# A change to a kernel

A Trainium2 kernel in raw Bass. Each change is traced through the code before it is run; then its result is given, and at the end why.

## The inputs

From the reference program:

~~~python
kernel_name = 'mk_gnn_resnorm_d1_gnn_r32_4e9b6c'
_drawn_inputs = setup_inputs
def setup_inputs(seed: int=0):
    np.random.seed(seed)
    _w = jnp.asarray
    def _rec_inputs():
        import jax
        import jax.numpy as jnp
        _gk = jax.random.key(seed)
        x = -0.000202 + 1 * jax.random.normal(jax.random.fold_in(_gk, 1), (3125, 128), jnp.float32)
        _s = jax.random.randint(jax.random.fold_in(_gk, 2), (25000,), 0, 3125, jnp.int32)
        _d = jax.random.randint(jax.random.fold_in(_gk, 3), (25000,), 0, 3125, jnp.int32)
        _loop = jnp.arange(3125, dtype=jnp.int32)
        src = jnp.concatenate([_s, _d, _loop])
        dst = jnp.concatenate([_d, _s, _loop])
        _o = jnp.argsort(dst, stable=True)
        src = src[_o]
        dst = dst[_o]
        edge_attr_128 = -8.513e-05 + 0.999844 * jax.random.normal(jax.random.fold_in(_gk, 12), (53125, 128), jnp.float32)
        return (x, src, dst, edge_attr_128)
    x, src, dst, edge_attr_128 = _rec_inputs()
    def _L0_gnn_setup():
        import jax, jax.numpy as jnp
        import numpy as np
        N_NODES = 50000
        N_EDGES = 20000
        EMB = 128
        BN_EPS = 1e-05
        key = jax.random.key(seed)
        ks = jax.random.split(key, 8)
        node_feat = jax.random.normal(ks[0], (N_NODES, EMB), dtype=jnp.float32)
        edge_feat = jax.random.normal(ks[1], (N_EDGES, EMB), dtype=jnp.float32)
        src = jax.random.randint(ks[2], (N_EDGES,), 0, N_NODES, dtype=jnp.int64)
        dst = jax.random.randint(ks[3], (N_EDGES,), 0, N_NODES, dtype=jnp.int64)
        eps = jnp.zeros((1,), dtype=jnp.float32)
        W1 = jax.random.normal(ks[4], (EMB, 2 * EMB), dtype=jnp.float32) * (1.0 / np.sqrt(EMB))
        b1 = jnp.zeros((2 * EMB,), dtype=jnp.float32)
        gamma = jnp.ones((2 * EMB,), dtype=jnp.float32)
        beta = jnp.zeros((2 * EMB,), dtype=jnp.float32)
        W2 = jax.random.normal(ks[5], (2 * EMB, EMB), dtype=jnp.float32) * (1.0 / np.sqrt(2 * EMB))
        b2 = jnp.zeros((EMB,), dtype=jnp.float32)
        return {'node_feat': node_feat, 'edge_feat': edge_feat, 'src': src, 'dst': dst, 'eps': eps, 'W1': W1, 'b1': b1, 'gamma': gamma, 'beta': beta, 'W2': W2, 'b2': b2}
    _L0_gnn_all = _L0_gnn_setup()
    _L0_gnn_in = {k: v for k, v in _L0_gnn_all.items() if k in ('eps', 'W1', 'b1', 'gamma', 'beta', 'W2', 'b2')}
    del _L0_gnn_all
    return {'x': x, 'src': src, 'dst': dst, 'edge_attr_128': edge_attr_128, 'L0_gnn_eps': _L0_gnn_in['eps'], 'L0_gnn_W1': _L0_gnn_in['W1'], 'L0_gnn_b1': _L0_gnn_in['b1'], 'L0_gnn_gamma': _L0_gnn_in['gamma'], 'L0_gnn_beta': _L0_gnn_in['beta'], 'L0_gnn_W2': _L0_gnn_in['W2'], 'L0_gnn_b2': _L0_gnn_in['b2']}
def setup_inputs(seed=0):
    import zlib
    import numpy as np
    out = dict(_drawn_inputs(seed))
    spreads = {'L0_gnn_b1': (0.0, 0.1),
     'L0_gnn_gamma': (1.0, 0.2),
     'L0_gnn_beta': (0.0, 0.1),
     'L0_gnn_b2': (0.0, 0.1)}
    factors = {}
    for name, (base, spread) in spreads.items():
        noise = np.random.default_rng([zlib.crc32(name.encode()), seed]).standard_normal(out[name].shape)
        drawn = base * np.exp(spread * noise) if base else spread * noise
        out[name] = jnp.asarray(drawn.astype(out[name].dtype))
    for name, factor in factors.items():
        out[name] = (out[name] * factor).astype(out[name].dtype)
    return out
~~~

## The kernel

This version passes the check below. Parts that the changes do not touch are left out, as marked.

~~~python
from contextlib import ExitStack
import concourse.bass as bass
from concourse import mybir
ALU = mybir.AluOpType
ACT = mybir.ActivationFunctionType
AX_X = mybir.AxisListType.X
F32 = mybir.dt.float32
F16 = mybir.dt.float16
BF16 = mybir.dt.bfloat16
I32 = mybir.dt.int32
P = 128
BANK = 512
LN_EPS = 1e-5
BN_EPS = 1e-5
ROWS = 2
GROUP = P * ROWS
WIN = 20
WIN_A = 12
FROM_B = 4
WIN_B = WIN - FROM_B
GROUPS_C = 156
BLOCKS_C = (10, 26, 31, 31, 30, 20, 8)
CHUNK = 2
CHUNKS = 4
SLOTS = 7
BATCH = 4
BATCHES = 3
CARRY = 8
RING_K = 6
AHEAD = 3
BANKS_C = 3
ACC = 3
SUMS = 5
BANKS_S = 3
LAG = 2
SETTLE = 2
MARGIN = 36
SPARE = 72
LOADS = 16
PAD = 8192
PARTS = 3
SPREAD = 4
X_RATE = 3
LATE = 14
BATCHES_G = 2
def gnn_layer(nc, x, src, dst, edge, eps, w1, b1, gamma, beta, w2, b2, out):
    N, D = x.shape
    E = src.shape[0]
    H = w1.shape[1]
    HH = H // P
    NT = -(-N // P)
    NL = N - (NT - 1) * P
    NB = -(-N // BANK)
    Q = -(-E // (2 * GROUP))
    QW = 2 * GROUP
    QL = E - (Q - 1) * QW
    QB = 16 * (Q // 16)
    G = 2 * Q
    GL = E - (G - 1) * GROUP
    T = G * ROWS
    GC = GROUPS_C
    NG = G - GC
    QC = GC // 2
    HJ = 2 * ROWS
    F = len(BLOCKS_C)
    ENDS = [sum(BLOCKS_C[:f + 1]) for f in range(F)]
    def nominal(g):
        return g * GROUP * N // E
    STARTS = [0] + [2 * ((nominal(g) - MARGIN) // 2) for g in ENDS[:-1]]
    CNT = 2 * -(-(nominal(GC - 1) + 1 + MARGIN + WIN) // 2)
    SIZES = [hi - lo for lo, hi in zip(STARTS, STARTS[1:] + [CNT])]
    KEYS_A = NT * WIN_A
    KEYS_B = NT * WIN_B
    KEYS = NT * WIN
    def in_window(w):
        return (w + 1) * NG // G > w * NG // G
    C_AT = [w for w in range(G) if not in_window(w)]
    G_AT = [w for w in range(G) if in_window(w)]
    C_OF = {w: m for m, w in enumerate(C_AT)}
    G_OF = {w: n for n, w in enumerate(G_AT)}
    READY = [C_AT[g - 1] + SETTLE for g in ENDS[:-1]] + [G]
    UNITS = NT * PARTS
    def units(w):
        for f in range(F - 1):
            if READY[f] <= w < READY[f + 1]:
                n, i = READY[f + 1] - READY[f], w - READY[f]
                return f, UNITS * i // n, UNITS * (i + 1) // n
        return 0, 0, 0
    EARLY = STARTS[-1] // BANK
    KB = -(-GC // CARRY)
    assert D == P and H == HH * P and 0 < GL and Q <= P and QW - QL <= GL and GC % 2 == 0 and ENDS[-1] == GC
    assert KEYS <= BANK and max(SIZES) <= BANK and C_AT[0] == 0 and G_AT[-1] == G - 1 and GC % CHUNK == 0
    assert NG > SLOTS and 4 * (NB - 1) + 1 == NT
    def width(b):
        return min(BANK, N - b * BANK)
    def rows_of(t):
        return NL if t == NT - 1 else P
    x_main = x[0:(NT - 1) * P, :].rearrange("(t p) d -> p t d", p=P)
    out_v = out[0:(NT - 1) * P, :].rearrange("(t p) d -> p t d", p=P)
    with ExitStack() as ctx:
        def sb(name, shape, dt=F32):
            return ctx.enter_context(nc.sbuf_tensor(name, shape, dt))
        def sem(name):
            return ctx.enter_context(nc.semaphore(name))
        big = sb("big", [P, NT * CNT // 2])
        at = [0]
        def part(n):
            v = big[:, at[0]:at[0] + n]
            at[0] += n
            assert at[0] <= NT * CNT // 2
            return v
        cnt = big[:, :].bitcast(F16).rearrange("p (t n) -> p t n", t=NT)
        hT = part(HH * N).rearrange("p (h n) -> p h n", h=HH)
        oN = part(NT * D).rearrange("p (t d) -> p t d", d=D)
        hit_all = part(NB * BANK).rearrange("p (b n) -> p b n", b=NB)
        msg = part(ROWS * D).rearrange("p (j d) -> p j d", d=D)
        grow = part(ROWS * D).rearrange("p (j d) -> p j d", d=D)
        iota_b = part(BANK)
        zeros = part(P)
        dcol = part(T)
        src_all = part(T).bitcast(I32)
        rl = part(2 * BANK).rearrange("p (a n) -> p a n", a=2)
        bst = part(HH * NB * 6).rearrange("p (h b s) -> p h b s", h=HH, b=NB)
        lst = part(NT * 6).rearrange("p (t s) -> p t s", s=6)
        lag = part(NT * 2).rearrange("p (t s) -> p t s", s=2)
        lsd, lrs, lnb = (part(NT) for _ in range(3))
        at[0] = 0
        relq, keyq, loq, srcf, dstf = (part(QW)[0:Q, :] for _ in range(5))
        hiq = part(QW)[0:Q, :].bitcast(I32)
        carryq, nextq = (part(GROUP)[0:QC, :] for _ in range(2))
        xN = sb("xN", [P, NT, D])
        xp = sb("xp", [P, NT, PARTS, D], BF16)
        aggT = sb("aggT", [P, N + WIN])
        w1_sb = sb("w1_sb", [P, H])
        w2_sb = sb("w2_sb", [P, HH, D])
        col = sb("col", [P, 3, HH])
        row = sb("row", [1, D + 1])
        ones = sb("ones", [P, P])
        ident = sb("ident", [P, P])
        iota_w = sb("iota_w", [P, BATCH * ROWS, WIN])
        iota_k = sb("iota_k", [P, KEYS_B + FROM_B], F16)
        iota_c = sb("iota_c", [P, CARRY, NT])
        pads = sb("pads", [P, ROWS])
        b2e = sb("b2e", [P, D + 1])
        rows = sb("rows", [P, 2, QW + 2])
        dstq = rows[0:Q, 0, 0:QW + 1].bitcast(I32)
        srcq = rows[0:Q, 1, 0:QW].bitcast(I32)
        xr = rows[:, :, 0:QW].rearrange("p a (t d) -> p a t d", d=D)
        firsts = sb("firsts", [1, G], I32)
        most = sb("most", [Q, HJ])
        least = sb("least", [Q, HJ])
        top = sb("top", [Q, HJ])
        bottom = sb("bottom", [Q, HJ])
        gap = sb("gap", [Q, 2])
        spot = sb("spot", [Q, 2])
        away = sb("away", [Q, 2])
        TESTS = 20
        over = sb("over", [Q, TESTS + 2])
        wide = sb("wide", [P, 1], I32)
        rel = sb("rel", [P, T])
        key = sb("key", [P, GC * ROWS, 2], F16)
        lo = sb("lo", [P, GC * ROWS, 2], F16)
        carry = sb("carry", [P, GC])
        srci = sb("srci", [P, NG * ROWS], I32)
        idx = sb("idx", [P, ROWS], I32)
        ebuf = sb("ebuf", [P, CHUNKS, CHUNK, ROWS * D])
        egat = sb("egat", [P, SLOTS, ROWS * D])
        hit_c = sb("hit_c", [P, BATCHES, BATCH * ROWS, WIN])
        hit_g = sb("hit_g", [P, BATCHES_G, BATCH * ROWS, WIN])
        hit_k = sb("hit_k", [P, RING_K, KEYS_A + KEYS_B], F16)
        hit_l = sb("hit_l", [P, RING_K, ROWS, P], F16)
        hit_n = sb("hit_n", [P, 2, CARRY, NT], F16)
        tick = sb("tick", [P, 2])
        bag = sb("bag", [P, HH, 2])
        sd = sb("sd", [P, HH])
        rsd = sb("rsd", [P, HH])
        scl = sb("scl", [P, HH])
        ms = sb("ms", [P, HH])
        sft = sb("sft", [P, HH])
        epsc = sb("epsc", [P, 2])
        warm = sb("warm", [1, 1])
        ps = ctx.enter_context(nc.psum_tensor("ps", [P, 8, BANK], F32))
        dst_loaded = sem("dst_loaded")
        src_loaded = sem("src_loaded")
        firsts_loaded = sem("firsts_loaded")
        x_loaded = sem("x_loaded")
        x_padded = sem("x_padded")
        row_loaded = sem("row_loaded")
        weights_loaded = sem("weights_loaded")
        tail_loaded = sem("tail_loaded")
        constants_made = sem("constants_made")
        ident_made = sem("ident_made")
        bounds_made = sem("bounds_made")
        rel_rows_made = sem("rel_rows_made")
        key_rows_made = sem("key_rows_made")
        carry_rows_made = sem("carry_rows_made")
        place_rows_made = sem("place_rows_made")
        src_rows_made = sem("src_rows_made")
        tests_made = sem("tests_made")
        worst_found = sem("worst_found")
        worst_shared = sem("worst_shared")
        rel_turned = sem("rel_turned")
        src_turned = sem("src_turned")
        lo_turned = sem("lo_turned")
        key_turned = sem("key_turned")
        carry_turned = sem("carry_turned")
        slots_made = sem("slots_made")
        lo_made = sem("lo_made")
        b2_shared = sem("b2_shared")
        b2_ready = sem("b2_ready")
        path_known = sem("path_known")
        x_turned = sem("x_turned")
        x_scaled = sem("x_scaled")
        x_rest_made = sem("x_rest_made")
        x_first_made = sem("x_first_made")
        x_middle_made = sem("x_middle_made")
        x_last_made = sem("x_last_made")
        x_b2_added = sem("x_b2_added")
        spare_zeroed = sem("spare_zeroed")
        chunk_hits_made = sem("chunk_hits_made")
        slot_hits_made = sem("slot_hits_made")
        key_hits_made = sem("key_hits_made")
        carry_hits_made = sem("carry_hits_made")
        window_summed = sem("window_summed")
        window_added = sem("window_added")
        counts_made = sem("counts_made")
        counts_stored = sem("counts_stored")
        sums_complete = sem("sums_complete")
        block_multiplied = sem("block_multiplied")
        block_added = sem("block_added")
        gen_rows_made = sem("gen_rows_made")
        gen_sources_made = sem("gen_sources_made")
        gen_rows_turned = sem("gen_rows_turned")
        gen_columns_made = sem("gen_columns_made")
        gen_iota_made = sem("gen_iota_made")
        gen_zeros_made = sem("gen_zeros_made")
        gen_edges_loaded = sem("gen_edges_loaded")
        gather_released = sem("gather_released")
        gen_rows_gathered = sem("gen_rows_gathered")
        gen_indices_staged = sem("gen_indices_staged")
        gen_messages_made = sem("gen_messages_made")
        gen_hits_made = sem("gen_hits_made")
        gen_products_made = sem("gen_products_made")
        hidden_made = sem("hidden_made")
        hidden_stored = sem("hidden_stored")
        hidden_stats_made = sem("hidden_stats_made")
        hidden_moments_made = sem("hidden_moments_made")
        deviation_made = sem("deviation_made")
        scale_steps = sem("scale_steps")
        table_warmed = sem("table_warmed")
        relu_half0_made = sem("relu_half0_made")
        half1_scaled = sem("half1_scaled")
        relu_half1_made = sem("relu_half1_made")
        rows_made = sem("rows_made")
        row_stats_made = sem("row_stats_made")
        row_moments_made = sem("row_moments_made")
        row_deviations_made = sem("row_deviations_made")
        row_inverses_made = sem("row_inverses_made")
        row_shifts_made = sem("row_shifts_made")
        rows_normalised = sem("rows_normalised")
        rows_written = sem("rows_written")
        slot_gathered = [sem(f"slot_gathered{k}") for k in range(SLOTS)]
        chunk_loaded = [sem(f"chunk_loaded{a}") for a in range(CHUNKS)]
        slot_loaded = [sem(f"slot_loaded{k}") for k in range(SLOTS)]
        def upper(v):
            return v.bitcast(BF16).rearrange("p t (d two) -> p t d two", two=2)[:, :, :, 1]
        block = ctx.enter_context(nc.Block())
        edge_g = edge[0:(G - 1) * GROUP, :].rearrange("(g p j) d -> p g (j d)", p=P, j=ROWS)
        tail_r = GL // ROWS
        tail_v = edge[(G - 1) * GROUP:(G - 1) * GROUP + tail_r * ROWS, :].rearrange("(p j) d -> p (j d)", j=ROWS)
        tail_1 = edge[E - 1:E, :]
        k_tail = (NG - 1) % SLOTS
        def pieces(b):
            return 4 * b, min(4 * b + 4, NT)
        def columns_of(g):
            return max(0, nominal(g) - MARGIN) // BANK, min(N - 1, nominal(g) + MARGIN + WIN) // BANK
        early_g = columns_of(GC)[0]
        X_ORDER = [0] + [b for i in range(NB) for b in (early_g + i, 1 + i) if (b < NB if b >= early_g else b == 1 + i)]
        X_ORDER = list(dict.fromkeys(X_ORDER))
        X_TILES = [(i, t) for i, b in enumerate(X_ORDER) for t in range(*pieces(b))]
        @block.sync
        def _(sp):
            sp.dma_start(dstq[0:QB, 0:QW], dst[0:QB * QW].rearrange("(q c) -> q c", c=QW)).then_inc(dst_loaded, 16)
            sp.dma_start(dstq[QB:Q - 1, 0:QW],
                         dst[QB * QW:(Q - 1) * QW].rearrange("(q c) -> q c", c=QW)).then_inc(dst_loaded, 16)
            sp.dma_start(dstq[Q - 1:Q, 0:QL], dst[(Q - 1) * QW:E].unsqueeze(0)).then_inc(dst_loaded, 16)
            sp.dma_start(dstq[Q - 1:Q, QL:QW], dst[E - (QW - QL):E].unsqueeze(0)).then_inc(dst_loaded, 16)
            sp.dma_start(xN[:, 0:NT - 1, :], x_main).then_inc(x_loaded, 16)
            sp.wait_ge(x_padded, 1)
            sp.dma_start(xN[0:NL, NT - 1, :], x[(NT - 1) * P:N, :]).then_inc(x_loaded, 16)
            def chunk(c):
                sp.dma_start(ebuf[:, c % CHUNKS, :, :],
                             edge_g[:, c * CHUNK:(c + 1) * CHUNK, :]).then_inc(chunk_loaded[c % CHUNKS], 16)
            def slot(n):
                k = n % SLOTS
                if n < NG - 1:
                    sp.dma_start(egat[:, k, :], edge_g[:, GC + n, :]).then_inc(slot_loaded[k], 16)
                else:
                    sp.dma_start(egat[tail_r:tail_r + 1, k, 0:D], tail_1).then_inc(tail_loaded, 16)
                    sp.dma_start(egat[0:tail_r, k, :], tail_v).then_inc(tail_loaded, 16)
                    sp.wait_ge(tail_loaded, 32)
                    sp.sem_inc(slot_loaded[k], 16)
            for n in range(SLOTS):
                slot(n)
                if n < CHUNKS:
                    chunk(n)
            sp.wait_ge(path_known, 1)
            flag = sp.value_load(wide[0:1, 0:1], min_val=0, max_val=1)
            with sp.If(flag != 0):
                def group(g):
                    sp.dma_start(ebuf[:, 0, 0, :], edge_g[:, g, :]).then_inc(gen_edges_loaded, 16)
                for a in range(CHUNKS):
                    sp.wait_ge(chunk_loaded[a], 16)
                for k in range(SLOTS):
                    sp.wait_ge(slot_loaded[k], 16)
                group(0)
                with sp.Fori(1, G - 1) as g:
                    sp.wait_ge(gen_messages_made, g * 2)
                    group(g)
                sp.wait_ge(gen_messages_made, (G - 1) * 2)
                sp.dma_start(ebuf[tail_r:tail_r + 1, 0, 0, 0:D], tail_1).then_inc(tail_loaded, 16)
                sp.wait_ge(tail_loaded, 16)
                sp.dma_start(ebuf[0:tail_r, 0, 0, :], tail_v).then_inc(gen_edges_loaded, 16)
            with sp.Else():
                for w in range(G):
                    if w in G_OF:
                        if G_OF[w] + SLOTS < NG:
                            sp.wait_ge(window_summed, w + 1)
                            slot(G_OF[w] + SLOTS)
                    elif C_OF[w] % CHUNK == CHUNK - 1 and C_OF[w] // CHUNK + CHUNKS < GC // CHUNK:
                        sp.wait_ge(window_summed, w + 1)
                        chunk(C_OF[w] // CHUNK + CHUNKS)
            for b in range(NB):
                t0, t1 = pieces(b)
                sp.wait_ge(rows_normalised, t1)
                if t1 < NT:
                    sp.dma_start(out_v[:, t0:t1, :], oN[:, t0:t1, :]).then_inc(rows_written, 16)
                else:
                    sp.dma_start(out[(NT - 1) * P:N, :], oN[0:NL, NT - 1, :]).then_inc(rows_written, 16)
            sp.wait_ge(rows_written, 16 * NB)
        @block.gpsimd
        def _(pool):
            nc.gpsimd.memset(xN[:, NT - 1, :], 0.0).then_inc(x_padded, 1)
            nc.gpsimd.iota(ident[:, :], [[1, P]], base=0, channel_multiplier=-1,
                           allow_small_or_imprecise_dtypes=True).then_inc(constants_made, 1)
            nc.gpsimd.memset(ones[:, :], 1.0).then_inc(constants_made, 1)
            nc.gpsimd.iota(spot[:, :], [[1, 2]], base=0, channel_multiplier=2,
                           allow_small_or_imprecise_dtypes=True).then_inc(constants_made, 1)
            nc.gpsimd.iota(pads[:, :], [[1, ROWS]], base=0, channel_multiplier=ROWS,
                           allow_small_or_imprecise_dtypes=True).then_inc(constants_made, 1)
            nc.gpsimd.iota(iota_w[:, :, :], [[0, BATCH * ROWS], [1, WIN]], base=0, channel_multiplier=0,
                           allow_small_or_imprecise_dtypes=True).then_inc(constants_made, 1)
            nc.gpsimd.iota(iota_k[:, :], [[1, KEYS_B + FROM_B]], base=0, channel_multiplier=0,
                           allow_small_or_imprecise_dtypes=True).then_inc(constants_made, 1)
            nc.gpsimd.iota(iota_c[:, :, :], [[0, CARRY], [1, NT]], base=1, channel_multiplier=0,
                           allow_small_or_imprecise_dtypes=True).then_inc(constants_made, 1)
            pool.wait_ge(path_known, 1)
            flag = pool.value_load(wide[0:1, 0:1], min_val=0, max_val=1)
            def gather(to, ix, op=ALU.bypass):
                pool.sem_inc(gather_released, 1)
                return nc.gpsimd.indirect_dma_start(to, None, x[:, :], bass.IndirectOffsetOnAxis(ap=ix, axis=0),
                                                    compute_op=op)
            with pool.If(flag != 0):
                nc.gpsimd.iota(iota_b, [[1, BANK]], base=0, channel_multiplier=0,
                               allow_small_or_imprecise_dtypes=True).then_inc(gen_iota_made, 1)
                pool.wait_ge(gen_sources_made, 1)
                with pool.Fori(0, G) as g:
                    pool.wait_ge(gen_messages_made, g * 2)
                    nc.gpsimd.tensor_copy(idx[:, 0:ROWS],
                                          src_all[:, bass.ds(g * ROWS, ROWS)]).then_inc(gen_indices_staged, 1)
                    pool.wait_ge(gen_indices_staged, g + 1)
                    for j in range(ROWS):
                        gather(grow[:, j, :], idx[:, j:j + 1]).then_inc(gen_rows_gathered, 16)
                    pool.wait_ge(gen_rows_gathered, g * 32 + 32)
            with pool.Else():
                for n in range(NG):
                    k = n % SLOTS
                    pool.wait_ge(slot_loaded[k], 16 * (n // SLOTS) + 16)
                    for j in range(ROWS):
                        m = n * ROWS + j
                        gather(egat[:, k, j * D:(j + 1) * D], srci[:, m:m + 1], ALU.add).then_inc(slot_gathered[k], 16)
                pool.wait_ge(x_rest_made, NB)
                pool.wait_ge(x_first_made, NB)
            pool.wait_ge(x_turned, NB)
            pool.wait_ge(b2_ready, 2)
            nc.gpsimd.tensor_tensor(xN[:, :, :], xN[:, :, :], b2e[:, 0:D].unsqueeze(1).to_broadcast([P, NT, D]),
                                    ALU.add).then_inc(x_b2_added, 1)
        @block.scalar
        def _(act):
            act.dma_start(srcq[0:QB, :], src[0:QB * QW].rearrange("(q c) -> q c", c=QW)).then_inc(src_loaded, 16)
            act.dma_start(srcq[QB:Q - 1, :],
                          src[QB * QW:(Q - 1) * QW].rearrange("(q c) -> q c", c=QW)).then_inc(src_loaded, 16)
            act.dma_start(srcq[Q - 1:Q, 0:QL], src[(Q - 1) * QW:E].unsqueeze(0)).then_inc(src_loaded, 16)
            act.dma_start(srcq[Q - 1:Q, QL:QW], src[E - (QW - QL):E].unsqueeze(0)).then_inc(src_loaded, 16)
            nexts = dst[QW:Q * QW - QW].rearrange("(q c) -> q c", c=QW)[:, 0:1]
            act.dma_start(dstq[0:Q - 2, QW:QW + 1], nexts, allow_slow_non_contiguous=True).then_inc(dst_loaded, 16)
            act.dma_start(row[0:1, 0:D], b2.unsqueeze(0)).then_inc(row_loaded, 16)
            act.dma_start(row[0:1, D:D + 1], eps.unsqueeze(0)).then_inc(row_loaded, 16)
            act.dma_start(firsts[0:1, 0:G - 1], dst[0:(G - 1) * GROUP].rearrange("(a g c) -> a g c", a=1, c=GROUP)[:, :, 0],
                          allow_slow_non_contiguous=True).then_inc(firsts_loaded, 16)
            act.dma_start(firsts[0:1, G - 1:G], dst[(G - 1) * GROUP:(G - 1) * GROUP + 1].unsqueeze(0)
                          ).then_inc(firsts_loaded, 16)
            act.dma_start(w1_sb[:, :], w1).then_inc(weights_loaded, 16)
            act.dma_start(w2_sb[:, :, :], w2.rearrange("(h p) d -> p h d", p=P)).then_inc(weights_loaded, 16)
            for k, v in enumerate((b1, gamma, beta)):
                act.dma_start(col[:, k, :], v.rearrange("(h p) -> p h", p=P),
                              allow_slow_non_contiguous=True).then_inc(weights_loaded, 16)
            act.wait_ge(constants_made, 2)
            nc.scalar.activation(warm[0:1, 0:1], ones[0:1, 0:1], ACT.Sqrt).then_inc(table_warmed, 1)
            act.wait_ge(src_loaded, 64)
            nc.scalar.activation(srcf, srcq, ACT.Copy).then_inc(src_rows_made, 1)
            act.wait_ge(lo_turned, 1)
            lo_v = lo[:, :, :].rearrange("p (q k) two -> p q k two", k=HJ)
            for a in range(2):
                last = nc.scalar.activation(lo_v[:, :, :, a], ps[:, 4, 0:T].rearrange("p (k q) -> p q k", q=Q)[:, 0:QC, :], ACT.Copy)
            last.then_inc(lo_made, 1)
            def scale_x(i):
                b = X_ORDER[i]
                act.wait_ge(x_turned, i + 1)
                nc.scalar.activation(aggT[:, b * BANK:b * BANK + width(b)], ps[:, ACC + i % 2, 0:width(b)], ACT.Copy,
                                     scale=b2e[:, D:D + 1]).then_inc(x_scaled, 1)
            act.wait_ge(b2_ready, 2)
            act.wait_ge(path_known, 1)
            flag = act.value_load(wide[0:1, 0:1], min_val=0, max_val=1)
            with act.If(flag != 0):
                for i in range(NB):
                    scale_x(i)
            with act.Else():
                act.wait_ge(firsts_loaded, 32)
                for m in range(GC):
                    if m % LOADS == 0:
                        regs = [act.alloc_register(f"first_act{m + i}") for i in range(LOADS)]
                        act.load(regs, firsts[0:1, m:m + LOADS])
                        lows = [nc.snap(r, donate=True, min_val=0, max_val=CNT - WIN) for r in regs]
                    act.wait_ge(counts_made, m + 1)
                    if m == GC - LATE:
                        act.wait_ge(spare_zeroed, 1)
                    if m > 0:
                        act.wait_ge(counts_stored, m)
                    nc.scalar.activation(cnt[:, :, bass.ds(lows[m % LOADS], WIN)],
                                         ps[:, m % BANKS_C, 0:KEYS].rearrange("p (t n) -> p t n", n=WIN),
                                         ACT.Copy).then_inc(counts_stored, 1)
                    if m < NB:
                        scale_x(m)
                    if m % SPREAD == 2 and m // SPREAD < NB:
                        b = m // SPREAD
                        t0, t1 = pieces(b)
                        nc.scalar.activation(xp[:, t0:t1, 0, :], upper(xN[:, t0:t1, :]), ACT.Copy).then_inc(x_first_made, 1)
                        act.wait_ge(x_rest_made, b + 1)
                        nc.scalar.activation(xp[:, t0:t1, 1, :], upper(xr[:, b % 2, 0:t1 - t0, :]),
                                             ACT.Copy).then_inc(x_middle_made, 1)
            act.wait_ge(weights_loaded, 80)
            for n in range(NB * HH):
                b, h = n // HH, n % HH
                act.wait_ge(hidden_made, n + 1)
                nc.scalar.activation(hT[:, h, b * BANK:b * BANK + width(b)], ps[:, n % BANKS_C, 0:width(b)],
                                     ACT.Identity, bias=col[:, 0, h:h + 1]).then_inc(hidden_stored, 1)
            act.wait_ge(hidden_moments_made, HH)
            nc.scalar.activation(sd[:, :], bag[:, :, 1], ACT.Sqrt, bias=epsc[:, 0:1]).then_inc(deviation_made, 1)
            act.wait_ge(scale_steps, 4)
            for b in range(NB):
                hb = hT[:, 0, b * BANK:b * BANK + width(b)]
                nc.scalar.activation(hb, hb, ACT.Relu, scale=scl[:, 0:1], bias=sft[:, 0:1]).then_inc(relu_half0_made, 1)
            for b in range(NB + 1):
                if b < NB:
                    t0, t1 = pieces(b)
                    r = rows_of(t1 - 1)
                    act.wait_ge(row_moments_made, t1)
                    nc.scalar.activation(lsd[0:r, t0:t1], lag[0:r, t0:t1, 1], ACT.Sqrt,
                                         bias=epsc[0:r, 1:2]).then_inc(row_deviations_made, 1)
                if b > 0:
                    t0, t1 = pieces(b - 1)
                    r = rows_of(t1 - 1)
                    act.wait_ge(row_shifts_made, b)
                    for t in range(t0, t1):
                        k = (t - t0) * D
                        nc.scalar.activation(oN[0:r, t, :], ps[0:r, (b + 3) % 8, k:k + D], ACT.Identity,
                                             scale=lrs[0:r, t:t + 1], bias=lnb[0:r, t:t + 1]).then_inc(rows_normalised, 1)
        @block.tensor
        def _(pe):
            pe.wait_ge(ident_made, 1)
            pe.wait_ge(row_loaded, 32)
            pe.wait_ge(constants_made, 2)
            nc.tensor.matmul(ps[:, 7, 0:D + 1], ones[0:1, :], row[0:1, :], start=True, stop=True).then_inc(b2_shared, 1)
            def turn(bank, v, n):
                for k in range(n):
                    last = nc.tensor.transpose(ps[:, bank, k * Q:(k + 1) * Q], v(k), ident[0:Q, 0:Q])
                return last
            rel_v = relq.rearrange("q (h p j) -> q h j p", h=2, j=ROWS)
            src_v = srcf.rearrange("q (h p j) -> q h j p", h=2, j=ROWS)
            key_v = keyq.rearrange("q (t p) -> q t p", p=P)
            lo_v = loq.rearrange("q (t p) -> q t p", p=P)
            carry_v = carryq.rearrange("q (h p) -> q h p", p=P)
            pe.wait_ge(rel_rows_made, 1)
            turn(2, lambda k: rel_v[:, k // ROWS, k % ROWS, :], HJ).then_inc(rel_turned, 1)
            pe.wait_ge(place_rows_made, 2)
            turn(4, lambda k: lo_v[:, k, :], HJ).then_inc(lo_turned, 1)
            pe.wait_ge(src_rows_made, 1)
            turn(6, lambda k: src_v[:, k // ROWS, k % ROWS, :], HJ).then_inc(src_turned, 1)
            pe.wait_ge(key_rows_made, 2)
            turn(3, lambda k: key_v[:, k, :], HJ).then_inc(key_turned, 1)
            pe.wait_ge(carry_rows_made, 2)
            for k in range(2):
                last = nc.tensor.transpose(ps[:, 5, k * QC:(k + 1) * QC], carry_v[:, k, :], ident[0:QC, 0:QC])
            last.then_inc(carry_turned, 1)
            pe.wait_ge(worst_found, 2)
            pe.wait_ge(b2_ready, 1)
            nc.tensor.matmul(ps[:, 7, 0:1], ones[0:Q, :], over[:, TESTS + 1:TESTS + 2], start=True,
                             stop=True).then_inc(worst_shared, 1)
            def turn_x(n0, n1):
                for n in range(n0, min(n1, NT)):
                    i, t = X_TILES[n]
                    t0, t1 = pieces(X_ORDER[i])
                    r = rows_of(t)
                    k = (t - t0) * P
                    if n == 0:
                        pe.wait_ge(x_loaded, 32)
                    if t == t0 and i >= 2:
                        pe.wait_ge(x_scaled, i - 1)
                    last = nc.tensor.transpose(ps[:, ACC + i % 2, k:k + r], xN[0:r, t, :], ident[0:r, 0:r])
                    if t == t1 - 1:
                        last.then_inc(x_turned, 1)
            pe.wait_ge(path_known, 1)
            flag = pe.value_load(wide[0:1, 0:1], min_val=0, max_val=1)
            pe.wait_ge(slots_made, 6)
            pe.wait_ge(lo_made, 1)
            pe.wait_ge(weights_loaded, 80)
            def hidden(n0, n1):
                for n in range(n0, n1):
                    b, h = n // HH, n % HH
                    pe.wait_ge(sums_complete, b + 1)
                    if n >= BANKS_C:
                        pe.wait_ge(hidden_stored, n - BANKS_C + 1)
                    nc.tensor.matmul(ps[:, n % BANKS_C, 0:width(b)], w1_sb[:, h * P:(h + 1) * P],
                                     aggT[:, b * BANK:b * BANK + width(b)], start=True,
                                     stop=True).then_inc(hidden_made, 1)
            with pe.If(flag != 0):
                turn_x(0, NT)
                pe.wait_ge(x_scaled, NB)
                pe.wait_ge(gen_rows_made, 1)
                dst_v = dstf.rearrange("q (h p j) -> q h j p", h=2, j=ROWS)
                turn(0, lambda k: dst_v[:, k // ROWS, k % ROWS, :], HJ).then_inc(gen_rows_turned, 1)
                pe.wait_ge(gen_columns_made, 2)
                pe.wait_ge(gen_iota_made, 1)
                pe.wait_ge(gen_zeros_made, 1)
                for b in range(NB):
                    last = nc.tensor.matmul(ps[:, b, :], zeros, iota_b, start=True, stop=False,
                                            skip_group_check=True)
                last.then_inc(gen_products_made, 1)
                with pe.Fori(0, G) as g:
                    for j in range(ROWS):
                        pe.wait_ge(gen_hits_made, g * ROWS + j + 1)
                        for b in range(NB):
                            last = nc.tensor.matmul(ps[:, b, :], msg[:, j, :], hit_all[:, b, :], start=False,
                                                    stop=False, skip_group_check=True)
                        last.then_inc(gen_products_made, 1)
                for b in range(NB):
                    last = nc.tensor.matmul(ps[:, b, :], zeros, iota_b, start=False, stop=True,
                                            skip_group_check=True)
                last.then_inc(gen_products_made, 1)
                pe.wait_ge(sums_complete, NB)
                hidden(0, EARLY * HH)
            with pe.Else():
                def multiply(f, u0, u1):
                    for u in range(u0, u1):
                        t, n = u // PARTS, u % PARTS
                        if f == 0 and u % (4 * PARTS) == 0:
                            pe.wait_ge(x_first_made, t // 4 + 1)
                            pe.wait_ge(x_middle_made, t // 4 + 1)
                            pe.wait_ge(x_last_made, t // 4 + 1)
                        if u == 0:
                            pe.wait_ge(counts_stored, ENDS[f])
                            if f < 2:
                                pe.wait_ge(x_scaled, NB)
                            if f >= 2:
                                pe.wait_ge(block_added, f - 1)
                        last = nc.tensor.matmul(ps[:, ACC + f % 2, 0:SIZES[f]], xp[:, t, n, :],
                                                cnt[:, t, STARTS[f]:STARTS[f] + SIZES[f]], start=(u == 0),
                                                stop=(u == UNITS - 1), skip_group_check=True)
                        if u == UNITS - 1:
                            last.then_inc(block_multiplied, 1)
                def edge_sum(w, j, rows_v, hits_v):
                    last = nc.tensor.matmul(ps[:, SUMS + w % BANKS_S, 0:WIN], rows_v[:, j * D:(j + 1) * D], hits_v,
                                            start=(j == 0), stop=(j == ROWS - 1))
                    if j == ROWS - 1:
                        last.then_inc(window_summed, 1)
                def counted(m):
                    return ps[:, m % BANKS_C, 0:KEYS].rearrange("p (t n) -> p t n", n=WIN)
                def counts_a(m):
                    pe.wait_ge(key_hits_made, m + 1)
                    if m >= BANKS_C:
                        pe.wait_ge(counts_stored, m - BANKS_C + 1)
                    if m > 0:
                        if (m - 1) % CARRY == 0:
                            pe.wait_ge(carry_hits_made, (m - 1) // CARRY + 1)
                        nc.tensor.matmul(counted(m)[:, :, 0], hit_l[:, (m - 1) % RING_K, 1, :],
                                         hit_n[:, (m - 1) // CARRY % 2, (m - 1) % CARRY, :], start=True, stop=False,
                                         skip_group_check=True)
                    nc.tensor.matmul(counted(m)[:, :, 0:WIN_A], hit_l[:, m % RING_K, 0, :],
                                     hit_k[:, m % RING_K, 0:KEYS_A].rearrange("p (t n) -> p t n", n=WIN_A),
                                     start=(m == 0), stop=False, skip_group_check=True)
                def counts_b(m):
                    nc.tensor.matmul(counted(m)[:, :, FROM_B:WIN], hit_l[:, m % RING_K, 1, :],
                                     hit_k[:, m % RING_K, KEYS_A:KEYS_A + KEYS_B].rearrange("p (t n) -> p t n", n=WIN_B),
                                     start=False, stop=True, skip_group_check=True).then_inc(counts_made, 1)
                for w in range(G):
                    f, u0, u1 = units(w)
                    ua = u0 + (u1 - u0 + 1) // 2
                    multiply(f, u0, ua)
                    if w >= BANKS_S:
                        pe.wait_ge(window_added, w - BANKS_S + 1)
                    if w in G_OF:
                        n = G_OF[w]
                        k = n % SLOTS
                        if n % BATCH == 0:
                            pe.wait_ge(slot_hits_made, n // BATCH + 1)
                        pe.wait_ge(slot_gathered[k], 32 * (n // SLOTS) + 32)
                        rows_v = egat[:, k, :]
                        hits = hit_g[:, n // BATCH % BATCHES_G, :, :]
                        h = n % BATCH * ROWS
                    else:
                        m = C_OF[w]
                        a = m // CHUNK % CHUNKS
                        if m % BATCH == 0:
                            pe.wait_ge(chunk_hits_made, m // BATCH + 1)
# ... lines 626 to 666 left out
        def _(dve):
# ... lines 668 to 736 left out
            def spread(v):
                return v.rearrange("p (q k) -> p q k", k=HJ)
            def banked(b):
                return ps[:, b, 0:T].rearrange("p (k q) -> p q k", q=Q)
# ... lines 741 to 788 left out
            with dve.Else():
                def hits(g, n, to):
                    r = rel[:, g * ROWS:(g + n) * ROWS]
                    return nc.vector.tensor_tensor(to[:, 0:n * ROWS, :], iota_w[:, 0:n * ROWS, :],
                                                   r.unsqueeze(2).to_broadcast([P, n * ROWS, WIN]), ALU.is_equal)
                def hits_c(b):
                    if b >= BATCHES:
                        dve.wait_ge(window_summed, C_AT[BATCH * (b - BATCHES + 1) - 1] + 1)
                    hits(b * BATCH, min(BATCH, GC - b * BATCH), hit_c[:, b % BATCHES, :, :]).then_inc(chunk_hits_made, 1)
                def hits_g(b):
                    if b >= BATCHES_G:
                        dve.wait_ge(window_summed, G_AT[BATCH * (b - BATCHES_G + 1) - 1] + 1)
                    hits(GC + b * BATCH, min(BATCH, NG - b * BATCH), hit_g[:, b % BATCHES_G, :, :]).then_inc(slot_hits_made, 1)
# ... lines 802 to 805 left out
                    def pairs(v):
                        return v.rearrange("p (n two) -> p n two", two=2)
# ... lines 808 to 817 left out
                def hits_n(b):
                    if b >= 2:
                        dve.wait_ge(counts_made, CARRY * (b - 1) + 1)
                    n = min(CARRY, GC - b * CARRY)
                    k = carry[:, b * CARRY:b * CARRY + n]
                    nc.vector.tensor_tensor(hit_n[:, b % 2, 0:n, :], iota_c[:, 0:n, :],
                                            k.unsqueeze(2).to_broadcast([P, n, NT]), ALU.is_equal
                                            ).then_inc(carry_hits_made, 1)
                def rest(b):
                    t0, t1 = pieces(b)
                    if b >= 2:
                        dve.wait_ge(x_middle_made, b - 1)
                        dve.wait_ge(x_last_made, b - 1)
                    nc.vector.tensor_tensor(xr[:, b % 2, 0:t1 - t0, :], xN[:, t0:t1, :], upper(xN[:, t0:t1, :]),
                                            ALU.subtract).then_inc(x_rest_made, 1)
                def part_3(b):
                    t0, t1 = pieces(b)
                    v = xr[:, b % 2, 0:t1 - t0, :]
                    dve.wait_ge(x_rest_made, b + 1)
                    nc.vector.tensor_tensor(xp[:, t0:t1, 2, :], v, upper(v), ALU.subtract).then_inc(x_last_made, 1)
                def add_block(f, done):
                    dve.wait_ge(block_multiplied, f + 1)
                    dve.wait_ge(window_added, done)
                    v = aggT[:, STARTS[f]:STARTS[f] + SIZES[f]]
                    nc.vector.tensor_tensor(v, v, ps[:, ACC + f % 2, 0:SIZES[f]], ALU.add).then_inc(block_added, 1)
# ... lines 843 to 852 left out
                for w in range(G + LAG):
# ... lines 854 to 878 left out
                    if w in C_OF:
                        m = C_OF[w]
                        if m + AHEAD < GC:
                            hits_k(m + AHEAD)
                        if m % BATCH == 1 and m + BATCH - 1 < GC:
                            hits_c(m // BATCH + 1)
                        if m % CARRY == 2 and m // CARRY + 1 < KB:
                            hits_n(m // CARRY + 1)
                    elif w in G_OF and G_OF[w] % BATCH == 1 and G_OF[w] + BATCH - 1 < NG:
                        hits_g(G_OF[w] // BATCH + 1)
                    if w % SPREAD == 1 and w // SPREAD < NB:
                        rest(w // SPREAD)
                        part_3(w // SPREAD)
                    if w == SPREAD * NB:
                        dve.wait_ge(lo_turned, 1)
                        dve.wait_ge(src_turned, 1)
# ... lines 895 to 949 left out
_INS = ["x", "src", "dst", "edge_attr_128", "L0_gnn_eps", "L0_gnn_W1", "L0_gnn_b1", "L0_gnn_gamma",
        "L0_gnn_beta", "L0_gnn_W2", "L0_gnn_b2"]
def kernel(**inputs):
# ... lines 953 to 958 left out
    for name in _INS:
        a = _np.ascontiguousarray(inputs[name])
        arrays[f"in_{name}_dram"] = a
        args.append(nc.dram_tensor(f"in_{name}_dram", a.shape, _mybir.dt.from_np(a.dtype), kind="ExternalInput").ap())
    out = nc.dram_tensor("out_0_dram", tuple(inputs["x"].shape), _mybir.dt.float32, kind="ExternalOutput").ap()
# ... lines 964 to 967 left out
~~~

## The check

Each version is built for the chip and then run in the instruction-level simulator with its race detector on. The run must end, and the outputs must be finite and agree with the reference within bounds. A version can fail by a data race, a semaphore race, a deadlock, NaN or inf, wrong values, a read of memory that it has not written, or a refusal by the build. The simulator fills memory that was never written with NaN and refuses most reads of bytes that still belong to an earlier tile. The race detector takes semaphore waits and drains, with what follows from them, as order. Queue order serves between TensorE's matmuls and transposes, except in the row-tile case below; on another engine it does not order a compute instruction's write after an earlier compute instruction's read, whatever the distance. It also counts as data races, when nothing orders them, two engines on one PSUM bank and 32-partition quadrant, reads included; two matmuls from different row tiles of one tiling mode into one bank and quadrant; and two Pool instructions in which different Q7 cores both read or both write the same 16 partitions, the cores being counted from each operand's start partition. A wait on an engine's compute instruction covers its earlier compute instructions. Most reads of SBUF or PSUM bytes last written under another tensor's name are refused, padding included.

## Change 1, to the kernel above

~~~diff
--- before.py
+++ after.py
@@ -19,7 +19,7 @@
 FROM_B = 4
 WIN_B = WIN - FROM_B
 GROUPS_C = 156
-BLOCKS_C = (10, 26, 31, 31, 30, 20, 8)
+BLOCKS_C = (6, 10, 16, 25, 31, 31, 23, 10, 4)
 CHUNK = 2
 CHUNKS = 4
 SLOTS = 7
@@ -39,10 +39,11 @@
 LOADS = 16
 PAD = 8192
 PARTS = 3
-SPREAD = 4
+SPREAD = 2
 X_RATE = 3
 LATE = 14
 BATCHES_G = 2
+KEEP = 24
 def gnn_layer(nc, x, src, dst, edge, eps, w1, b1, gamma, beta, w2, b2, out):
     N, D = x.shape
     E = src.shape[0]
@@ -357,7 +358,6 @@
             pool.wait_ge(path_known, 1)
             flag = pool.value_load(wide[0:1, 0:1], min_val=0, max_val=1)
             def gather(to, ix, op=ALU.bypass):
-                pool.sem_inc(gather_released, 1)
                 return nc.gpsimd.indirect_dma_start(to, None, x[:, :], bass.IndirectOffsetOnAxis(ap=ix, axis=0),
                                                     compute_op=op)
             with pool.If(flag != 0):
@@ -369,6 +369,7 @@
                     nc.gpsimd.tensor_copy(idx[:, 0:ROWS],
                                           src_all[:, bass.ds(g * ROWS, ROWS)]).then_inc(gen_indices_staged, 1)
                     pool.wait_ge(gen_indices_staged, g + 1)
+                    pool.sem_inc(gather_released, 1)
                     for j in range(ROWS):
                         gather(grow[:, j, :], idx[:, j:j + 1]).then_inc(gen_rows_gathered, 16)
                     pool.wait_ge(gen_rows_gathered, g * 32 + 32)
@@ -376,6 +377,7 @@
                 for n in range(NG):
                     k = n % SLOTS
                     pool.wait_ge(slot_loaded[k], 16 * (n // SLOTS) + 16)
+                    pool.sem_inc(gather_released, 1)
                     for j in range(ROWS):
                         m = n * ROWS + j
                         gather(egat[:, k, j * D:(j + 1) * D], srci[:, m:m + 1], ALU.add).then_inc(slot_gathered[k], 16)
~~~

### Trace

1. The hunks.
   - `BLOCKS_C` goes from 7 to 9 blocks. This moves `F`, `ENDS`, `STARTS`, `SIZES`, `READY`, `units`, the slices of `cnt` and the alternation of banks `ACC + f % 2`.
   - `SPREAD` goes from 4 to 2. It paces the x split: `xp`, `xr`, `x_first_made`, `x_middle_made`, `x_rest_made`, `x_last_made`.
   - `KEEP = 24` is a new name with no printed use.
   - `pool.sem_inc(gather_released, 1)` leaves `gather`.
   - In the general loop it now comes once per group, before the two gathers.
   - In the windowed loop it now comes once per slot.

2. Sizes. N = 3125 and E = 53125, so Q = 104, G = 208, NT = 25, NB = 7, NG = 52 and UNITS = 75. The new tuple sums to 156, so `ENDS[-1] == GC` holds. `ENDS` = 6, 16, 32, 57, 88, 119, 142, 152, 156. With nominal(g) = 256g // 17, `STARTS` = 0, 54, 204, 444, 822, 1288, 1756, 2102, 2252, and CNT = 2392. `SIZES` = 54, 150, 240, 378, 466, 468, 346, 150, 140. The largest, 468, is inside one 512-column bank. `EARLY` = 2252 // 512 = 4; before the change it was 2192 // 512 = 4 as well. The assert on `max(SIZES)` closes the shape question.

3. Schedule of blocks. `in_window` holds at w = 3, 7, 11, and so on, so C_AT[m] = m + m // 3. `READY` = 8, 22, 43, 76, 118, 159, 190, 203, 208. Block 0 spreads its 75 units over w = 8..21, block 3 over 76..117, and block 7 over 203..207 at 15 units each. At w = 8, u0 = 0, u1 = 75 // 14 = 5 and ua = 3. Each block's counts are gated by `pe.wait_ge(counts_stored, ENDS[f])`, and reuse of a bank by `pe.wait_ge(block_added, f - 1)`. Block 0 waits for 6 stored counts, whose windows end at w = 6, so the wait does not depend on a window later than w = 8. The last block's code is left out.

4. What does block 0 need from x? At u = 0, `if f == 0 and u % (4 * PARTS) == 0:` makes PE wait for `x_first_made` >= 1, `x_middle_made` >= 1 and `x_last_made` >= 1. The first two are incremented in the scalar block, in its windowed loop, under `if m % SPREAD == 2 and m // SPREAD < NB:`.

5. Does that condition still fire? With SPREAD = 4 it held at m = 2, 6, 10, ..., 26, seven times, for b = 0..6. With SPREAD = 2, `m % 2` is 0 or 1: m = 0 gives 0, m = 1 gives 1, m = 2 gives 0, m = 78 gives 0, m = 155 gives 1. It never equals 2. The body is therefore never emitted: no copy into `xp[:, t0:t1, 0, :]` or `xp[:, t0:t1, 1, :]`, and no increment of either semaphore. No other printed line increments them.

6. Vector side. `if w % SPREAD == 1 and w // SPREAD < NB:` still fires, at w = 1, 3, 5, 7, 9, 11, 13. `rest(0)` and `rest(1)` carry no middle wait. `rest(2)`, at w = 5, runs `dve.wait_ge(x_middle_made, b - 1)` with value 1. The semaphore stays at 0, so the vector queue stops there. The Trainium architecture page says each engine has its own instruction stream and that engines synchronise only through semaphores, so nothing else can release this wait.

7. The rest of the chain. PE either starves on vector work first (`window_added`, later hits) or reaches w = 8 and stops at `x_first_made` >= 1. Scalar then starves at `counts_made`. Pool's tail wants `pool.wait_ge(x_first_made, NB)`, which is also unreachable, so `x_b2_added` never comes and sync never sees `rows_normalised`.

8. Could the general branch avoid this? With `flag != 0` none of these waits run. The flag's tests are left out. The drift of sorted destinations is about sqrt(50000)/2 = 112 edges, or 6.6 nodes, against MARGIN = 36, so the windowed path is the one expected.

9. `gather_released`. Only Pool increments it, now 52 times in place of 104 in the windowed path and 208 in place of 416 in the general one. No wait for it is in the printed lines. The gathers' own gates, `slot_loaded` before and `slot_gathered` after, are unchanged.

10. Earlier race? The second `rest` moves from w = 5 to w = 3 and overwrites `srcq`, which scalar read for `src_rows_made`. PE waits for that before any window, so a vector wait on a window sum carries the order; that vector wait is in left-out lines.

11. Weighing. The block table fits. The scalar condition that can no longer be true starves vector and PE on every schedule of the windowed path, well before an output exists. The forecast is a hang, with vector stopped at `x_middle_made` and PE lacking `x_first_made`.

Verdict before the run: it deadlocks (chance of passing: 2 in 100).

### Result

The version deadlocked.

~~~text
DeadlockException: Deadlock detected!
simulate(): machine quiescent with 5 timeline(s) still parked — deadlock:
  The program has branches, so an instruction said to be still to come may never run.
  Core 0: DVE is stuck at I-5136 (EventSemaphore, just before kernel.py:833): x_middle_made (Sem133) is 0 and must be >= 1. Nothing found on this core adds to it.
  Core 0: SP is stuck at I-123 (DMACopy, kernel.py:298): window_summed (Sem141) is 7 and must be >= 8. PE I-2500 (Matmult, kernel.py:585) would add 1, but comes 3 instructions after I-2496, where PE is stuck; 200 more instructions would add to it.
  Core 0: ACT is stuck at I-973 (EventSemaphore, just before kernel.py:442): counts_made (Sem143) is 6 and must be >= 7. PE I-2520 (Matmult, kernel.py:605) would add 1, but comes 18 instructions after I-2496, where PE is stuck; 149 more instructions would add to it.
  Core 0: PE is stuck at I-2496 (EventSemaphore, just before kernel.py:585): window_added (Sem142) is 4 and must be >= 5. DVE I-5143 (TensorTensor, kernel.py:880) would add 1, but comes 5 instructions after I-5136, where DVE is stuck; 203 more instructions would add to it.
  Core 0: PL is stuck at I-493 (EventSemaphore, just before kernel.py:361): slot_loaded1 (Sem191) is 16 and must be >= 32. SP I-123 (DMACopy, kernel.py:298) would add 16, but SP is stuck at it; 6 more instructions would add to it.
~~~

## Trying a fix

Steps 5 and 6 explain vector's `x_middle_made` at 0: remainder 2 needs a possible value, here 1. Step 3 overlooks `x_scaled`: block 0 at w = 8 needs seven, but `scale_x(6)` likely awaits that window's later count. An eight-group first block supplies `READY[0]` = 11.

~~~diff
--- before.py
+++ after.py
@@ -20,5 +20,5 @@
 WIN_B = WIN - FROM_B
 GROUPS_C = 156
-BLOCKS_C = (6, 10, 16, 25, 31, 31, 23, 10, 4)
+BLOCKS_C = (8, 8, 16, 25, 31, 31, 23, 10, 4)
 CHUNK = 2
 CHUNKS = 4
@@ -445,5 +445,5 @@
                     if m < NB:
                         scale_x(m)
-                    if m % SPREAD == 2 and m // SPREAD < NB:
+                    if m % SPREAD == 1 and m // SPREAD < NB:
                         b = m // SPREAD
                         t0, t1 = pieces(b)
~~~

The scalar copies now fire at m = 1, 3, ..., 13, and each vector `rest` needs only an earlier copy. Block 0 starts at w = 11, after group 6 is counted at w = 8; its later x pieces also arrive in time. `ENDS[1]` stays 16, and `SIZES` begins 84, 120. The left-out pace of `turn_x` and the vector work at w = 14 remain the risks; passing is likely. Chance of passing: 80 in 100.

The patched version passed the check.

The pass confirms that the new remainder gives `x_first_made` and `x_middle_made` their increments, so the patch cures the reported deadlock (it was not run on a chip). The first-block change was not tested alone, and its "likely" rests on left-out lines; it gives up the boundary at group 6 and three windows of earlier start. "each vector `rest` needs only an earlier copy" is wrong: `rest(0)` and `rest(1)` need none, and later calls also wait for `x_last_made`.

## Why change 1 failed

The rule, from the code and the message: a wait whose increments are never emitted cannot pass. With `SPREAD` at 4 a remainder of 2 was possible, and `READY[0]` was 14, well after the window that counts group 6. A chip would hang too, since the Trainium skill's page on debugging hangs lists unsatisfiable semaphore waits as a cause (not run).

The trace in hindsight. The forecast of a hang was right, and steps 5 and 6 decided it. The failing run settles two open alternatives: the windowed branch was taken, as step 8 expected, and of step 7's two endings for PE the first happened, before w = 8. Steps 3 and 4 left out block 0's wait for `x_scaled`; the failing run stopped too early to test it. Step 1 passed over `if w == SPREAD * NB:`, which the change moves from w = 28 to w = 14. Step 10's vector wait rested on left-out lines. The patched version keeps the `gather_released` move and `SPREAD = 2`, and the checker found no fault in either.

To carry over. When a constant serves as a modulus in several schedule tests, check every literal remainder compared with it against the new range, and list which semaphore increments vanish if a test can no longer hold. When a block is moved earlier, recheck all the waits at its start.
